# A change to a kernel

A Trainium2 kernel in raw Bass for eight cores. Each change is traced through the code before it is run; then its result is given, and at the end why.

## The inputs

The reference program's inputs, by name, type and shape, before any split over the cores:

~~~text
L0_attn_x: float32 [4, 2048, 2048]
L0_attn_Wq: float32 [2048, 1024]
L0_attn_Wk: float32 [2048, 1024]
L0_attn_Wkg1: float32 [2048, 16]
L0_attn_Wkg2: float32 [16, 1024]
L0_attn_bkg2: float32 [1024]
L0_attn_Wv: float32 [2048, 2048]
L0_attn_Wg: float32 [2048, 2048]
L0_attn_bg: float32 [2048]
L0_attn_Wo: float32 [2048, 2048]
L0_ffn_w_gate: float32 [8192, 2048]
L0_ffn_w_up: float32 [8192, 2048]
L0_ffn_w_down: float32 [2048, 8192]
~~~

## The kernel

This version passes the check below. Parts that the changes do not touch are left out, as marked.

~~~python
import contextlib
import numpy as np
import concourse.bass as bass
import concourse.mybir as mybir
from concourse.bass_utils import run_bass_kernel_spmd
F32 = mybir.dt.float32
BF16 = mybir.dt.bfloat16
FP16 = mybir.dt.float16
FP8 = mybir.dt.float8e4
I8T = mybir.dt.int8
AF = mybir.ActivationFunctionType
OP = mybir.AluOpType
AX = mybir.AxisListType
D = 2048
# ... lines 15 to 17 left out
TOK = 1024
NCH = TOK // CH
GA = 512
CPG = GA // CH
NG = TOK // GA
I8 = 8192
EPS = 1e-5
# ... lines 25 to 38 left out
NS = 32
RING = 6
SUMS_ATT = "av" * 5 + "vav" * 6 + "a" * (6 + 8 + 40 + 6)
class Own:
    def __init__(self, h, sem):
        self.h, self.sem, self.n, self.last, self.met = h, sem, {}, None, {}
    def __call__(self, instr, sem=None):
        sem = self.sem if sem is None else sem
        self.n[sem.name] = self.n.get(sem.name, 0) + 1
        self.last = (sem, self.n[sem.name])
        instr.then_inc(sem, 1)
        return self.last
    def wait(self):
        if self.last:
            self.h.wait_ge(*self.last)
    def need(self, tok):
        if tok and self.met.get(tok[0].name, 0) < tok[1]:
            self.met[tok[0].name] = tok[1]
            self.h.wait_ge(*tok)
def gate_up_order():
    alone, both = list(range(NS)), list(range(NS, 64))
# ... lines 60 to 62 left out
    steps.append(("g", 0, (1,)))
    for oc in alone[1:]:
        steps += [("g", oc, (1,)), ("u", oc - 1, (1,))]
# ... lines 66 to 72 stand in the diff
        table.append([(k + i, g) for i, g in enumerate(grps)])
        k += len(grps)
    return table, k
UNITS, NUNIT = unit_table()
LAST_UNIT = [max(k for us in UNITS for k, g in us if g == gg) for gg in range(2)]
FIRST_UP = min(s for s in range(NGU) if STEPS_GU[s][0] == "u")
FIRST_1 = min(s for s in range(NGU) if 1 in STEPS_GU[s][2])
FIRST_C = max(s for s in range(NGU) if 0 in STEPS_GU[s][2]) + 1
# ... lines 81 to 87 stand in the diff
        self.n, self.what, self.entry, self.pos = n, what, entry, pos
        self.eng, self.count, self.slot, self.prev = eng, count, slot, prev
        self.nth = prev.nth + 1 if prev else 1
        self.col = 64 * (what[0] == "u") + what[1]
def entry_table():
    ents, at_step, jobs, first = [], [], [], {}
# ... lines 94 to 100 stand in the diff
        turn[0] += 1
        jobs.append(Job(len(jobs), what, entry, entry.i if entry else len(ents) - 1, eng, count[eng],
                        slot, last.get(slot)))
        last[slot] = jobs[-1]
    def add_sum(eng, slots):
        what = next(sums)
        sums_left[what[0]] -= 1
        add_job(what, None, eng, slots)
    def add(what, step, slots):
        e = Entry(len(ents), what, step)
        ents.append(e)
        if what in first:
            e.of = first[what]
            e.of.stored = True
        else:
            first[what] = e
            add_job(what, e, "t", slots)
            e.job = jobs[-1]
        return e
    for eng in SUMS_ATT:
# ... lines 121 to 133 stand in the diff
            elif sums_left["d"] and not sums_left["u"] and dma + JOB <= pe:
# ... lines 135 to 159 stand in the diff
            ns[e.slot] += 1
            e.nstore = ns[e.slot]
        if e.of is not None:
            nl[e.slot] += 1
            e.nload = nl[e.slot]
    return ents, at_step, jobs
ENTS, ENT_AT, JOBS = entry_table()
SUMS, FJOBS = JOBS[:len(SUMS_ATT)], JOBS[len(SUMS_ATT):]
def sums_done(kind, eng):
# ... lines 169 to 178 stand in the diff
    assert min(s for s in range(NSTEP) for j in jobs_of_step(s)
               if j.what[0] == "gud"[m] and j.entry) > STEP_SUM[m] + 1
class Transform:
    def __init__(self, n, nq, rot, t_had, vfree, afree, base, prep=None):
        self.n, self.nq = n, nq
# ... lines 184 to 188 left out
        spare, self.M, self.A = free[0], free[1], free[2:4]
        idx, self.pairs = list(self.out), []
        def rec(lo, m):
# ... lines 192 to 196 left out
            for i in range(m // 2):
                a, b = lo + i, lo + m // 2 + i
                sa, sb = idx[a], idx[b]
                self.pairs.append((sa, sb, spare, lo + m - 1, m == nq))
                idx[a], spare = spare, sa
        rec(0, nq)
        self.idx, self.spare = idx, spare
        self.finals = [x for p in self.pairs if p[4] for x in (p[2], p[1])]
        self.free = [spare, self.M] + self.A
# ... lines 206 to 214 stand in the diff
            while im < na and vb > 0 and self.t_abs[im] is not None and self.t_abs[im] < t:
                self.t_max[im] = t
                im, vb = im + 1, vb - 1.3
            while ia < na and ab > 0:
                p = np_ - na // 2 + ia // 2
                if self.t_pair[p] is None or self.t_pair[p] >= t:
                    break
                if ia >= 2 and self.t_max[max(1, ia - 2)] is None:
                    break
                self.t_abs[ia] = t
                ia, ab = ia + 1, ab - 2.0
            t += 1
        self.t_fold = t
        self.t_col = t + 1
        self.t_bc = t + 2
        t = t + 2
        self.t_q, self.t_qc = [], []
        vb, ab = vfree(t), afree(t)
        while len(self.t_qc) < nq:
# ... lines 234 to 237 left out
            while len(self.t_qc) < len(self.t_q) and ab > 0 and self.t_q[len(self.t_qc)] <= t:
                self.t_qc.append(t)
                ab -= 2.0
            t += 1
            vb, ab = vfree(t), afree(t)
        self.t_end = t
XF = [
    Transform(0, 4, 4, -13, lambda t: 9.0, lambda t: 9.0, (8, 0, 0, 0, 0, 0),
              ([-22 + 2 * c for c in range(4)], [-21 + 2 * c for c in range(4)],
# ... lines 247 to 255 stand in the diff
assert DOWN_FIRST or XF[2].t_bc + 2 < STEP_SUM[2] and STEP_SUM[2] + 2 < NGU
def wo_order(G, u):
    if G:
        return u % 4, u // 4
# ... lines 260 to 277 left out
def build():
# ... lines 279 to 296 left out
    y_out = nc.dram_tensor("y", [TOK, D], F32, kind="ExternalOutput").ap()
    tern_gu = nc.dram_tensor("tern_gu", [2 * NS * 128, D], FP8, kind="Internal").ap()
    tern_d = nc.dram_tensor("tern_d", [64 * 128, D], FP8, kind="Internal").ap()
    x1_d = nc.dram_tensor("x1_d", [TOK, D], BF16, kind="Internal").ap()
    top = contextlib.ExitStack()
    RA = lambda name, shape, dt: top.enter_context(nc.sbuf_tensor(name, shape, dt))
    SEM = lambda name: top.enter_context(nc.semaphore(name))
# ... lines 304 to 314 left out
    bst = RA("bst", [128, CPG, 24], F32)
    mv = RA("mv", [128, CPG, 2], F32)
    rstd = RA("rstd", [128, CPG], F32)
    bstw = RA("bstw", [128, CPG, 24], F32)
    mvw = RA("mvw", [128, CPG, 2], F32)
    rstdw = RA("rstdw", [128, CPG], F32)
# ... lines 321 to 324 left out
    deq8 = [RA(f"deq8_{g}", [128, CPG], F32) for g in range(2)]
# ... lines 326 to 332 left out
    KB = 1024
    O_X, O_R, O_P0, O_K, O_Q0, O_Q1 = 0, 32 * KB, 64 * KB, 96 * KB, 128 * KB, 144 * KB
    O_W, O_M = 160 * KB, 184 * KB
# ... lines 336 to 341 left out
    wfb = [AT(f"wfb{i}", [128, D], F32, off) for i, off in enumerate(
        [O_W + 8 * KB * i for i in range(3)] + [O_X + 8 * KB * i for i in range(4)] + [O_M + 8 * KB])]
    tq = [AT(f"tq{i}", [128, 16, 128], FP8, O_M + 2 * KB * ((i - 2) % RING + (4 if i < 2 else 0)))
# ... lines 345 to 387 left out
    ps = [top.enter_context(nc.psum_tensor(f"ps{i}", [128, 512], F32)) for i in range(8)]
# ... lines 389 to 393 left out
    SLOTS = [xT_q + xh, xT_q + xh] + [
        [quad(P2[g], q) for q in range(16)] + [quad(xq[g], q).bitcast(FP16) for q in range(4)]
        for g in range(2)]
    XQ_DST = [[quad(xq[g], q) for q in range(4)] for g in range(2)] + [
# ... lines 398 to 405 stand in the diff
    s_wkf, s_wk = [SEM(f"wk_loaded{i}") for i in range(3)], [SEM(f"wk_cast{i}") for i in range(2)]
    s_lv, s_lr, s_lx = SEM("ln_var"), SEM("ln_rstd"), SEM("ln_done")
# ... lines 408 to 426 left out
    s_wm, s_we = SEM("wo_mm"), SEM("wo_evacuated")
    s_xl = [SEM(f"x_res_loaded{g}") for g in range(2)]
# ... lines 429 to 435 stand in the diff
    s_tl = [SEM(f"tern_loaded{i}") for i in range(RING)]
    s_gu, s_gue, s_sig, s_sg = SEM("gu_mm"), SEM("gu_evacuated"), SEM("g_sigmoid"), SEM("g_silu")
    s_dn, s_dnb, s_dev = SEM("dn_tile_used"), SEM("dn_bank_done"), SEM("dn_evacuated")
    s_pv, s_pr, s_xh = SEM("prep_var"), SEM("prep_rstd"), SEM("xhat_ready")
    s_hb, s_hbe = SEM("had_bank_done"), SEM("had_bank_evacuated")
    s_fw, s_ab, s_mx = SEM("butterfly_final"), SEM("abs_done"), SEM("max_taken")
    s_mr, s_mtp = SEM("max_ready"), SEM("max_transposed")
# ... lines 443 to 455 stand in the diff
            return
        prev = ENTS[e.i - RING]
        if prev.step is not None:
            h.wait_ge(*used(prev.step))
        if prev.stored:
            h.wait_ge(s_st[prev.slot], 16 * prev.nstore)
    def job_loaded(h, j):
        h.wait_ge(s_wfl[j.slot], 16 * j.nth)
    def wait_job(h, j):
        h.wait_ge({"a": s_wab, "v": s_wav, "t": s_ter}[j.eng], j.count)
    def copy_of(what):
        kind, i = what
        if kind == "d":
            return tern_d[i * 128:(i + 1) * 128, :]
        r = 2 * i + "gu".index(kind)
        return tern_gu[r * 128:(r + 1) * 128, :]
# ... lines 472 to 487 left out
    def tensor_program(t):
# ... lines 489 to 642 left out
        def gates(e, n):
            r, h, oc, half = RU[("g", e, n)], 2 * e + n // 4, n // 2 % 2, n % 2
# ... lines 645 to 723 left out
        def wo_part(G, u, js):
            cb, ci = wo_order(G, u)
# ... lines 726 to 771 left out
        def hadamard_quad(x, q):
            src = SLOTS[x.n][q]
            if q == 0:
                if x.n < 2:
                    t.wait_ge(s_hbe, x.b_hb)
                else:
                    t.wait_ge(s_gue, LAST_UNIT[x.n - 2] + 1)
# ... lines 779 to 787 left out
        def max_transposes(x):
            t.wait_ge(s_mr, x.n + 1)
            if x.b_bc:
                t.wait_ge(s_bcc, x.b_bc)
# ... lines 792 to 796 left out
        def broadcast(x, i):
            diag = SLOTS[x.n][x.M if i else x.spare].bitcast(F32)[:, 512:1024]
            t.wait_ge(s_dg, x.b_bc + i + 1)
            if i:
                t.wait_ge(s_bcc, x.b_bc + i)
# ... lines 802 to 816 left out
        def wait_tile(e):
            if e.job is not None:
                t.wait_ge(s_ter, e.job.count)
            else:
                t.wait_ge(s_tl[e.slot], 16 * e.nload)
        def gate_up(step):
# ... lines 823 to 870 stand in the diff
            v.memset(tile[:], 1.0)
        for i, val in enumerate(CVALS):
            ms = v.memset(cst_t[:, i:i + 1], val)
        ms.then_inc(s_set, 1)
        def x_stats(n):
            v.wait_ge(s_xin[n % 2], 16 * (n // 2 + 1))
            if n >= 1:
                own.wait()
# ... lines 879 to 881 left out
            own.wait()
# ... lines 883 to 885 left out
        def x_norm(n):
# ... lines 887 to 889 left out
            v.tensor_scalar(out=xhat_dst(n), in0=xin[n % 2][:], scalar1=mvx[:, n % 2, 0:1],
                            scalar2=rstdx[:, n % 2:n % 2 + 1], op0=OP.subtract,
                            op1=OP.mult).then_inc(s_lx, 1)
# ... lines 893 to 897 left out
        def k_decay(n, half):
# ... lines 899 to 901 left out
            v.tensor_tensor(out=kp[:, c, half * 512:(half + 1) * 512], in0=ps[half][:, 0:512],
                            in1=dec_of(n, half)[:], op=OP.mult).then_inc(s_kpe[half], 1)
# ... lines 904 to 913 left out
        v.tensor_tensor(out=wkg2_t[64:65, :], in0=bk_tmp[64:65, :], in1=wkg2_t[64:65, :],
                        op=OP.subtract).then_inc(s_set, 1)
# ... lines 916 to 983 left out
        def gates(e, n):
            r, h, oc, half = RU[("g", e, n)], 2 * e + n // 4, n // 2 % 2, n % 2
# ... lines 986 to 1085 left out
        def wo_stats(G, u):
            cb, ci = wo_order(G, u)
# ... lines 1088 to 1093 left out
        def x1_sum(G, ci):
            a = a_t[ci % 2 if G else ci]
            v.wait_ge(s_ar, 4 * G + ci + 1)
            tok = own(v.tensor_scalar(out=a[:], in0=a[:], scalar1=mvw[:, ci, 0:1],
# ... lines 1098 to 1109 left out
        def weight_scales(n):
# ... lines 1111 to 1114 left out
            own.wait()
# ... lines 1116 to 1122 left out
        def clamp(e):
            v.wait_ge(s_wsc, e.job.count)
# ... lines 1125 to 1127 left out
            v.tensor_scalar(out=tq[e.slot][:].rearrange("p j c -> p (j c)"),
                            in0=wfb[e.job.slot][:].bitcast(I8T)[:, 0:D], scalar1=1.0, scalar2=-1.0,
                            op0=OP.min, op1=OP.max, saturate=False).then_inc(s_ter, 1)
# ... lines 1131 to 1133 left out
        def aggregate(c, sem=None):
            own.wait()
            own(v.bn_aggr(out=mv[:, c, :], in_=bst[:, c, :]), sem)
        def xhat(x, c):
            v.wait_ge(s_pr, x.n * CPG + c + 1)
            if x.n == 1 and c == 0:
                v.wait_ge(s_xq, 4)
            v.tensor_scalar(out=xh[c], in0=x_res[:, x.n * CPG + c, :], scalar1=mv[:, c, 0:1],
                            scalar2=rstd[:, c:c + 1], op0=OP.subtract,
                            op1=OP.mult).then_inc(s_xh, 1)
        def butterfly(x, p):
            sa, sb, sp, quads, final = x.pairs[p]
            S, w = SLOTS[x.n], written[x.n]
            v.wait_ge(s_hbe, x.b_hb + 4 * (quads + 1))
            for slot in (sa, sb, sp):
                own.need(w.get(slot))
            w[sp] = own(v.tensor_tensor(out=S[sp], in0=S[sa], in1=S[sb], op=OP.add),
                        s_fw if final else None)
            own.need(w[sp])
            w[sb] = own(v.tensor_tensor(out=S[sb], in0=S[sa], in1=S[sb], op=OP.subtract),
                        s_fw if final else None)
            w[sa] = w[sb]
        def max_take(x, j):
            S, w = SLOTS[x.n], written[x.n]
            v.wait_ge(s_ab, x.b_ab + j + 1)
            own.need(w.get(x.M))
            w[x.M] = own(v.tensor_tensor(out=S[x.M], in0=S[x.A[0]] if j == 1 else S[x.M],
                                         in1=S[x.A[j % 2]], op=OP.max), s_mx)
        def fold(x):
            m = SLOTS[x.n][x.M]
            own.wait()
            own(v.tensor_tensor(out=m[:, 0:1024], in0=m[:, 0:1024], in1=m[:, 1024:2048], op=OP.max))
            own.wait()
            own(v.tensor_tensor(out=m[:, 0:512], in0=m[:, 0:512], in1=m[:, 512:1024], op=OP.max),
                s_mr)
        def diag(x, i, col):
            d = SLOTS[x.n][x.M if i else x.spare].bitcast(F32)[:, 512:1024]
            own.wait()
# ... lines 1172 to 1175 left out
        def columns(x):
# ... lines 1177 to 1180 left out
            own.wait()
            if x.n < 2:
                own(v.tensor_scalar(out=am1[g][:], in0=amx[:], scalar1=CW2 / HS, scalar2=EPS,
                                    op0=OP.mult, op1=OP.max))
                own.wait()
                own(v.reciprocal(out=kcol[:], in_=am1[g][:]))
                own.wait()
# ... lines 1188 to 1193 left out
            else:
                own(v.tensor_tensor(out=amx[:], in0=amx[:], in1=am1[g][:], op=OP.mult))
                own.wait()
                own(v.tensor_scalar(out=gcol[:], in0=amx[:], scalar1=CW8 / HS, scalar2=EPS,
                                    op0=OP.mult, op1=OP.max))
                own.wait()
                own(v.reciprocal(out=kcol[:], in_=gcol[:]))
                own.wait()
                own(v.tensor_tensor(out=kcol[:], in0=kcol[:], in1=am1[g][:], op=OP.mult))
                own.wait()
# ... lines 1204 to 1208 left out
        def bcast_copy(x, i):
            v.wait_ge(s_bc, x.b_bc + i + 1)
            dst = bc_g[x.n][:] if i else SLOTS[x.n][x.spare].bitcast(F32)[:, 0:512]
            tok = own(v.tensor_copy(out=dst, in_=bank7[:, 0:512]), s_bcc)
            if i == 0:
                scaled[x.n] = tok
        def quantise(x, i):
            own.need(scaled[x.n])
            if i >= 4:
                v.wait_ge(s_xq, x.b_q + i - 3)
            S = SLOTS[x.n]
            k = S[x.spare].bitcast(F32)[:, 0:512]
            v.tensor_tensor(out=int8_tile(x, i).rearrange("p (j f) -> p j f", j=4),
# ... lines 1222 to 1246 stand in the diff
                for c, at in enumerate(x.t_stats):
                    if at == step:
                        x1_sum(x.n, c)
                        own.wait()
# ... lines 1251 to 1273 left out
        def silu(keep):
            while len(pending) > keep:
                n, P, tok = pending.pop(0)
                v.wait_ge(s_sig, n + 1)
                own.need(tok)
                silu_at[0] = own(v.tensor_tensor(out=P, in0=P, in1=sig_scr[n % 4][:], op=OP.mult), s_sg)
        silu_at, n_gate = [None], [0]
        def gate_up(step):
# ... lines 1282 to 1289 stand in the diff
                P = P2[g][:, oc, :]
                v.wait_ge(s_gu, k + 1)
                if kind == "g":
                    tok = own(v.tensor_tensor(out=P, in0=ps[k % 4][:, 0:512], in1=bc_g[g][:],
# ... lines 1294 to 1301 left out
        for step in range(WO0, 0):
# ... lines 1303 to 1309 left out
        for step in range(NSTEP):
# ... lines 1311 to 1317 left out
                if j.entry:
                    clamp(j.entry)
# ... lines 1320 to 1333 stand in the diff
        sums = iter([j for j in SUMS if j.eng == "a"])
        def weight_abs(j):
            job_loaded(s, j)
            w = wfb[j.slot][:]
# ... lines 1338 to 1342 left out
        def x_rstd(n):
# ... lines 1344 to 1346 left out
            own(s.activation(out=rstdx[:, n % 2:n % 2 + 1], in_=mvx[:, n % 2, 1:2], func=AF.Ln,
                             bias=EPS))
            own.wait()
            own(s.activation(out=rstdx[:, n % 2:n % 2 + 1], in_=rstdx[:, n % 2:n % 2 + 1],
                             func=AF.Exp, scale=-0.5), s_lr)
        def x_transposed(n):
            c = x_chunk(n)
            for half in range(2):
# ... lines 1355 to 1357 left out
                s.activation(out=xT[:, half * 8:half * 8 + 8, c * 128:(c + 1) * 128],
                             in_=psb[4 + half].rearrange("p (j f) -> p j f", j=8),
                             func=AF.Copy).then_inc(s_xte, 1)
        def gate_ln(n, half):
# ... lines 1362 to 1364 left out
            own.wait()
            if n >= 2:
                s.wait_ge(s_lm, 2 * (n - 1))
            s.activation(out=gk[n % 2][:, half * 512:(half + 1) * 512], in_=ps[6][:, 0:512],
                         func=AF.Ln, bias=1.0).then_inc(s_gk, 1)
        def decay(n, half):
# ... lines 1371 to 1376 left out
            s.activation(out=dec_of(n, half)[:], in_=ps[2 + half][:, 0:512], func=AF.Exp,
                         scale=-1.0 / 16.0, bias=-LN16).then_inc(s_dec, 1)
        own(s.activation(out=rstdx[:, 0:1], in_=cst_t[:, 1:2], func=AF.Ln, bias=EPS))
        own.wait()
# ... lines 1381 to 1435 left out
        def decays(h):
# ... lines 1437 to 1442 left out
            s.activation(out=dl[:, 8 * h:8 * h + 8], in_=gkc[:, :, CH - 1], func=AF.Exp,
                         scale=-1.0 / 16.0).then_inc(s_e, 1)
# ... lines 1445 to 1461 left out
        def o_copy(e, c):
            n = 8 * e + c
            s.wait_ge(s_om, n + 1)
            s.activation(out=o_h[:, 2 * e:2 * e + 2, c, :],
                         in_=ps[6 + n % 2][:, 0:512].rearrange("p (h f) -> p h f", h=2),
                         func=AF.Copy).then_inc(s_oe, 1)
        def gate_sig(e, n):
            r, h, oc, half = RU[("g", e, n)], 2 * e + n // 4, n // 2 % 2, n % 2
# ... lines 1470 to 1475 left out
        def o_rstd(e):
            s.wait_ge(s_ov, e + 1)
            own(s.activation(out=rstdo[:], in_=mvo[:, :, 1], func=AF.Ln, bias=EPS))
            own.wait()
# ... lines 1480 to 1493 left out
        def wo_copy(G, u):
            cb, ci = wo_order(G, u)
# ... lines 1496 to 1498 left out
            s.activation(out=a_t[ci % 2 if G else ci][:, cb * 512:(cb + 1) * 512],
                         in_=ps[u % 4][:, 0:512], func=AF.Copy).then_inc(s_we, 1)
            if cb == 3:
                wo_rstd(4 * G + ci)
        def wo_rstd(n):
# ... lines 1504 to 1506 left out
            own.wait()
            own(s.activation(out=rstdw[:, col], in_=rstdw[:, col], func=AF.Exp, scale=-0.5), s_ar)
        bank16 = psh[4:7]
        def scale(j):
            job_loaded(s, j)
            m = "gud".index(j.what[0])
            s.wait_ge(s_sc2, m + 1)
# ... lines 1514 to 1523 stand in the diff
                s.wait_ge(s_xh, c + 1)
            own(s.activation(out=rstd[:, c:c + 1], in_=mv[:, c, 1:2], func=AF.Ln, bias=EPS))
            own.wait()
            own(s.activation(out=rstd[:, c:c + 1], in_=rstd[:, c:c + 1], func=AF.Exp, scale=-0.5), s_pr)
        def transposed(x, c):
            for half in range(2):
                u = x.n * 24 + 2 * c + half
                s.wait_ge(s_hb, u + 1)
                s.activation(out=P2[1][:, 48 + half * 8:56 + half * 8, c * 128:(c + 1) * 128],
                             in_=bank16[u % 3].rearrange("p (j f) -> p j f", j=8),
                             func=AF.Copy).then_inc(s_hbe, 1)
        def hadamard_out(x, q):
            for jo in range(4):
                u = x.b_hb + 4 * q + jo
                s.wait_ge(s_hb, u + 1)
                s.activation(out=SLOTS[x.n][x.out[q]][:, jo * 512:(jo + 1) * 512],
                             in_=ps[4 + u % 3][:, 0:512], func=AF.Copy).then_inc(s_hbe, 1)
        def absolute(x, j):
            s.wait_ge(s_fw, x.b_fw + j + 1)
            if j >= 2:
                s.wait_ge(s_mx, x.b_mx + max(1, j - 2))
            s.activation(out=SLOTS[x.n][x.A[j % 2]], in_=SLOTS[x.n][x.finals[j]],
                         func=AF.Abs).then_inc(s_ab, 1)
        def widen(x, i):
            s.wait_ge(s_q8, x.b_q + i + 1)
            s.activation(out=XQ_DST[x.n][i], in_=int8_tile(x, i), func=AF.Copy).then_inc(s_xq, 1)
        def beside_first(step):
            for x in XF:
                for c, at in enumerate(x.t_stats):
                    if at + 1 == step:
                        prep_rstd(x, c)
                for c, at in enumerate(x.t_tr):
                    if at == step:
                        transposed(x, c)
                if step in x.had:
                    hadamard_out(x, step - x.had[0])
        def beside_last(step):
            for x in XF:
                for j in range(x.nq):
                    if x.t_abs[j] == step:
                        absolute(x, j)
                for i in range(x.nq):
                    if x.t_qc[i] == step:
                        widen(x, i)
        for step in range(WO0, 0):
            if step == -7:
# ... lines 1570 to 1577 left out
        for step in range(NSTEP):
# ... lines 1579 to 1581 left out
            if step < NGU:
                if STEPS_GU[step][0] == "g":
                    for k, g in UNITS[step]:
                        s.wait_ge(s_gue, k + 1)
                        if n_gate >= 4:
                            s.wait_ge(s_sg, n_gate - 3)
# ... lines 1588 to 1608 stand in the diff
        p.dma_start(out=wkg1_t[:], in_=wkg1.rearrange("p (j c) -> p j c", j=16)
                    ).then_inc(s_cst[0], 16)
# ... lines 1611 to 1667 left out
        p.dma_start(out=rows(x1_d), in_=x_res[:]).then_inc(s_x1s, 16)
        for j in FJOBS:
            e = j.entry
            if e and e.stored:
# ... lines 1672 to 1691 stand in the diff
            if n >= 2:
                y.wait_ge(s_lx, n - 1)
# ... lines 1694 to 1698 left out
        def load_job(j):
            if j.prev:
                wait_job(y, j.prev)
            if j.slot not in seen and 3 <= j.slot < 7:
                y.wait_ge(s_x1s, 16)
                y.wait_ge(s_xh, 8)
            if j.slot not in seen and j.slot == 7:
                y.wait_ge(s_gue, NUNIT)
                y.wait_ge(s_sg, 2 * 64)
            seen.add(j.slot)
            kind, i = j.what
            y.dma_start(out=wfb[j.slot][:], in_=src[kind][i * 128:(i + 1) * 128, :]
                        ).then_inc(s_wfl[j.slot], 16)
# ... lines 1712 to 1729 left out
        njob = 0
# ... lines 1731 to 1737 left out
        for n in range(12, 16):
            load_job(JOBS[njob])
            load_job(JOBS[njob + 1])
            load_job(JOBS[njob + 2])
            njob += 3
            load_x(n)
# ... lines 1744 to 1758 stand in the diff
        block.vector(vector_program)
        block.scalar(scalar_program)
# ... lines 1761 to 1764 left out
def stage_shared(inp):
# ... lines 1766 to 1769 left out
    after = (jj > ii).astype(np.float32)
    bias = f(inp["L0_attn_bkg2"]).reshape(1, 1024)
# ... lines 1772 to 1822 left out
~~~

## The check

Each version is built for the chip and then run in the instruction-level simulator with its race detector on. The run must end, and the outputs must be finite and agree with the reference within bounds. A version can fail by a data race, a semaphore race, a deadlock, NaN or inf, wrong values, a read of memory that it has not written, or a refusal by the build. The simulator fills memory that was never written with NaN and refuses most reads of bytes that still belong to an earlier tile. The race detector takes semaphore waits and drains, with what follows from them, as order. Queue order serves between TensorE's matmuls and transposes, except in the row-tile case below; on another engine it does not order a compute instruction's write after an earlier compute instruction's read, whatever the distance. It also counts as data races, when nothing orders them, two engines on one PSUM bank and 32-partition quadrant, reads included; two matmuls from different row tiles of one tiling mode into one bank and quadrant; and two Pool instructions in which different Q7 cores both read or both write the same 16 partitions, the cores being counted from each operand's start partition. A wait on an engine's compute instruction covers its earlier compute instructions. Most reads of SBUF or PSUM bytes last written under another tensor's name are refused, padding included.

## Change 1, to the kernel above

~~~diff
--- before.py
+++ after.py
@@ -66,7 +66,8 @@
     return steps + [("u", NS - 1, (1,))]
 STEPS_GU = gate_up_order()
 NGU = len(STEPS_GU)
-NSTEP = NGU + 128
+DN1, DNJ, LAST = NGU + 48, NGU + 96, NGU + 106
+NSTEP = NGU + 112
 def unit_table():
     table, k = [], 0
     for kind, oc, grps in STEPS_GU:
@@ -81,7 +82,7 @@
 T8, T9 = FIRST_C + 1, NGU + 2
 class Entry:
     def __init__(self, i, what, step):
-        self.i, self.slot, self.what, self.step = i, i % RING, what, step
+        self.i, self.slot, self.what, self.step, self.at = i, i % RING, what, step, step
         self.job, self.of, self.stored, self.nstore, self.nload = None, None, False, 0, 0
 class Job:
     def __init__(self, n, what, entry, pos, eng, count, slot, prev):
@@ -94,7 +95,7 @@
     count, last, turn = {"a": 0, "v": 0, "t": 0}, {}, [0]
     sums = iter([(kind, i) for kind in "gud" for i in range(64)])
     sums_left = {"g": 64, "u": 64, "d": 64}
-    JOB, COPY = 3.35, 0.84
+    JOB, COPY, EARLY = 3.35, 0.84, 16
     def add_job(what, entry, eng, slots):
         count[eng] += 1
         slot = slots[turn[0] % len(slots)]
@@ -121,13 +122,15 @@
         add_sum(eng, (0, 1, 2))
     pe, dma, nd, sd = 0.0, 0.0, 0, None
     for s, (kind, oc, grps) in enumerate(STEPS_GU):
-        slots = (0, 1, 2) if s < 10 or s >= FIRST_C - 2 else (0, 1, 2, 3, 4, 5, 6)
+        slots = (0, 1, 2) if s < 10 or s >= FIRST_C + 24 else (0, 1, 2, 5, 6)
+        if 10 <= s < FIRST_C - 2:
+            slots = (0, 1, 2, 3, 4, 5, 6)
         new = (kind, oc) not in first
         at_step.append(add((kind, oc), s, slots))
         dma = max(dma, pe - 8.0) + (JOB + COPY * (oc < NS) if new else COPY)
         pe = max(pe, dma - 8.0) + 3.45 * len(grps) + (3.6 if T8 <= s < T8 + 16 else 0.0)
         n = 0
-        while n < len(grps) and s >= NS - 2:
+        while n < len(grps) and s >= NS + 2:
             if sums_left["u"] and (dma + JOB <= pe or sums_left["u"] > FIRST_UP - 6 - s):
                 add_sum("a", slots)
                 dma += JOB
@@ -135,25 +138,16 @@
                 add_sum("a", slots)
                 dma += JOB
                 sd = s
-            elif sd and not sums_left["d"] and s > sd + 3 and dma + JOB + COPY <= pe:
-                add(("d", nd), None, slots)
+            elif nd < EARLY and sd and not sums_left["d"] and s > sd + 3 and dma + JOB + COPY <= pe:
+                add(("d", 3 * nd), None, slots)
+                ents[-1].at = s
                 nd += 1
                 dma += JOB + COPY
             else:
                 break
             n += 1
-    for s in range(128):
-        slots = (0, 1, 2, 7)
-        if s >= nd and s < 64:
-            nd = s + 1
-            dma += JOB
-        at_step.append(add(("d", s % 64), NGU + s, slots))
-        dma = max(dma, pe - 8.0) + COPY
-        pe += 3.9
-        if nd < 64 and dma + JOB + COPY <= pe:
-            add(("d", nd), None, slots)
-            nd += 1
-            dma += JOB + COPY
+    for s in range(112):
+        at_step.append(add(("d", s % 48 if s < 96 else s - 48), NGU + s, (0, 1, 2, 7)))
     ns, nl = [0] * RING, [0] * RING
     for e in ents:
         if e.stored:
@@ -169,10 +163,12 @@
     return max([j.count for j in JOBS if j.entry is None and j.eng == eng and
                 "gud".index(j.what[0]) <= "gud".index(kind)], default=0)
 def upto(step):
-    return ENT_AT[min(step + 2, NSTEP - 1)].i + 1
+    return ENT_AT[min(step + (3 if step >= 10 else 2), NSTEP - 1)].i + 1
 def jobs_of_step(step):
     lo = upto(step - 1) if step > -1 else 0
     return [j for j in FJOBS if lo <= j.pos < upto(step)]
+def copies_after(step):
+    return [e for e in ENTS if e.of is not None and ENTS[e.i - RING].at + 1 == step]
 STEP_SUM = [None] + [1 + max(s for s in range(NGU) for j in jobs_of_step(s)
                              if j.entry is None and j.what[0] == kind) for kind in "ud"]
 for m in (1, 2):
@@ -206,9 +202,9 @@
         self.b_hb, self.b_fw, self.b_ab, self.b_mx, self.b_bc, self.b_q = base
         np_, na = len(self.pairs), nq
         self.t_pair, self.t_abs, self.t_max = [None] * np_, [None] * na, [None] * na
-        t, ip, ia, im = t_had, 0, 0, 1
+        t, ip, ia, im, vb, ab = t_had, 0, 0, 1, 0.0, 0.0
         while im < na:
-            vb, ab = vfree(t), afree(t)
+            vb, ab = vfree(t) + min(vb, 0.0), afree(t) + min(ab, 0.0)
             while ip < np_ and vb > 0 and self.had[self.pairs[ip][3]] < t:
                 self.t_pair[ip] = t
                 ip, vb = ip + 1, vb - 2.6
@@ -247,9 +243,9 @@
                [-20 + 2 * c for c in range(4)])),
     Transform(1, 4, 4, 4, lambda t: 1.7, lambda t: 1.7, (32, 4, 4, 3, 2, 4),
               ([-12 + 4 * c for c in range(4)], [1, 1, 2, 2], [2, 2, 3, 3])),
-    Transform(2, 16, 2, T8, lambda t: 5.3 if t < T8 + 16 else 2.2, lambda t: 2.0,
+    Transform(2, 16, 2, T8, lambda t: 5.3 if t < T8 + 16 else 2.4, lambda t: 2.0,
               (48, 8, 8, 6, 4, 8)),
-    Transform(3, 16, 2, T9, lambda t: 5.3 if t < T9 + 16 else 3.4, lambda t: 2.5,
+    Transform(3, 16, 2, T9, lambda t: 5.8 if t < T9 + 16 else 3.1, lambda t: 2.3,
               (112, 24, 24, 21, 5, 24))]
 assert XF[0].t_end <= 0 and XF[1].t_end < FIRST_1 and STEP_SUM[1] > XF[1].t_bc + 2
 DOWN_FIRST = STEP_SUM[2] + 2 < XF[2].t_col
@@ -398,8 +394,10 @@
         [SLOTS[2 + g][XF[2 + g].idx[q]].bitcast(BF16) for q in range(16)] for g in range(2)]
     y_t = [[SLOTS[2 + g][XF[2 + g].free[c]] for c in range(CPG)] for g in range(2)]
     late = [SLOTS[2][XF[2].idx[q]] for q in range(16)]
-    x1_t = [[late[g * 4 + c].bitcast(BF16) for c in range(CPG)] for g in range(2)]
-    out_t = [[late[8 + 2 * c + h].bitcast(F32) for h in range(2)] for c in range(CPG)]
+    x1_t = [[wfb[c // 2][:].bitcast(BF16)[:, c % 2 * D:(c % 2 + 1) * D] for c in range(CPG)],
+            [late[c].bitcast(BF16) for c in range(CPG)]]
+    out_t = [[wfb[(2, 7)[c % 2]][:, h * 1024:(h + 1) * 1024] for h in range(2)] for c in range(CPG)]
+    out_t += [[late[4 + 2 * c + h].bitcast(F32) for h in range(2)] for c in range(CPG)]
     own_v, own_a = SEM("own_vector"), SEM("own_scalar")
     s_cst, s_set = [SEM(f"consts{i}") for i in range(2)], SEM("setup_vector")
     s_xin = [SEM(f"x_loaded{i}") for i in range(2)]
@@ -429,7 +427,7 @@
     s_av, s_ar, s_x1 = SEM("attn_var"), SEM("attn_rstd"), SEM("x1_ready")
     s_wab, s_wav = SEM("weight_abs"), SEM("weight_abs_vector")
     s_sr, s_sm, s_sc2 = SEM("stat_red"), SEM("stat_mm"), SEM("stat_scale")
-    s_x1s, s_x1l = SEM("x1_saved"), SEM("x1_loaded")
+    s_x1s, s_x1l = SEM("x1_saved"), [SEM(f"x1_loaded{i}") for i in range(8)]
     s_wfl = [SEM(f"wf_loaded{i}") for i in range(8)]
     s_wsc, s_ter = SEM("weight_scaled"), SEM("weight_ternary")
     s_st = [SEM(f"tern_stored{i}") for i in range(RING)]
@@ -443,13 +441,14 @@
     s_dg, s_bc, s_bcc = SEM("diag_ready"), SEM("bcast_mm"), SEM("bcast_copied")
     s_q8, s_xq = SEM("q_int8"), SEM("q_bf16")
     s_fv, s_fr, s_fo = SEM("final_var"), SEM("final_rstd"), SEM("final_sum")
-    s_yst = SEM("y_stored")
+    s_yst = [SEM(f"y_stored{i}") for i in range(8)]
     def used(step):
         if step < NGU:
             return s_gu, UNITS[step][-1][0] + 1
         d = step - NGU
         if d % 16 == 15:
             return s_dnb, (d // 16 + 1) * 4
+        assert step < LAST
         return s_dn, d // 16 * 15 + d % 16 + 1
     def wait_slot(h, e):
         if e.i < RING:
@@ -823,48 +822,58 @@
             e = ENT_AT[step]
             wait_tile(e)
             for k, g in UNITS[step]:
-                if k >= 4:
-                    t.wait_ge(s_gue, k - 3)
+                t.wait_ge(s_gue, k - 3) if k >= 4 else t.wait_ge(s_we, 29 + k)
                 for j in range(16):
                     if j % 4 == 0 and step in (0, FIRST_1):
                         t.wait_ge(s_xq, 4 * g + j // 4 + 1)
                     mm = t.matmul(out=ps[k % 4][:, 0:512], lhsT=tq[e.slot][:, j, :],
                                   rhs=xq[g][:, j, :], start=(j == 0), stop=(j == 15))
                 mm.then_inc(s_gu, 1)
+        def down_part(step, g, tok, bank):
+            k4 = (step - NGU) % 16
+            w = tq[ENT_AT[step].slot][:].rearrange("p j c -> p (j c)")
+            for kk in range(4):
+                mm = t.matmul(out=ps[bank][:, 0:512],
+                              lhsT=XQ_DST[2 + g][k4][:, kk * 512 + tok * 128:
+                                                     kk * 512 + tok * 128 + 128],
+                              rhs=w[:, kk * 512:(kk + 1) * 512], start=(k4 == 0 and kk == 0),
+                              stop=(k4 == 15 and kk == 3))
+            return mm
         def down(step):
-            e = ENT_AT[step]
-            d = step - NGU
-            g, cb, k4 = d // 64, d // 16 % 4, d % 16
-            wait_tile(e)
-            if cb == 0:
-                t.wait_ge(s_xq, 8 + 16 * g + k4 + 1)
-            w = tq[e.slot][:].rearrange("p j c -> p (j c)")
-            for tok in range(CPG):
-                if k4 == 0:
-                    if d == 0:
-                        t.wait_ge(s_gue, NUNIT)
-                    else:
-                        t.wait_ge(s_dev, (d // 16 - 1) * 4 + tok + 1)
-                for kk in range(4):
-                    mm = t.matmul(out=ps[tok][:, 0:512],
-                                  lhsT=XQ_DST[2 + g][k4][:, kk * 512 + tok * 128:
-                                                         kk * 512 + tok * 128 + 128],
-                                  rhs=w[:, kk * 512:(kk + 1) * 512], start=(k4 == 0 and kk == 0),
-                                  stop=(k4 == 15 and kk == 3))
-                if k4 == 15:
-                    mm.then_inc(s_dnb, 1)
+            b, k4 = (step - NGU) // 16, (step - NGU) % 16
+            wait_tile(ENT_AT[step])
+            if b in (0, 3):
+                t.wait_ge(s_xq, 8 + 16 * (b // 3) + k4 + 1)
+            for g in range(2) if b == 6 else (b // 3,):
+                for tok in range(CPG):
+                    if k4 == 0 and b == 0:
+                        t.wait_ge(s_gue, NUNIT - 3 + tok)
+                    elif k4 == 0 and b != 3:
+                        t.wait_ge(s_dev, 4 * (0, 0, 1, 2, 2, 3, 4 + g)[b] + tok + 1)
+                    mm = down_part(step, g, tok, tok + 4 * (b in (3, 5) or g and b == 6))
+                    if k4 == 15:
+                        mm.then_inc(s_dnb, 1)
             if k4 < 15:
                 mm.then_inc(s_dn, 1)
+        def down_last():
+            for g in range(2):
+                for tok in range(CPG):
+                    for step in range(LAST, NSTEP):
+                        if g == 0 and tok == 0:
+                            wait_tile(ENT_AT[step])
+                        mm = down_part(step, g, tok, 4 * g + tok)
+                    mm.then_inc(s_dnb, 1)
         weight_sums(0)
         for step in range(WO0 + 4, 0):
             beside(step)
             wo_unit(step >= WO1, step - (WO1 if step >= WO1 else WO0))
-        for step in range(NSTEP):
+        for step in range(LAST):
             beside(step)
             for n in (1, 2):
                 if step == STEP_SUM[n] + 1:
                     weight_sums(n)
             gate_up(step) if step < NGU else down(step)
+        down_last()
     def vector_program(v):
         own = Own(v, own_v)
         for tile in (t1p[0], t1p[1], t1o):
@@ -1222,25 +1231,25 @@
                             in0=S[x.idx[i]].rearrange("p (j f) -> p j f", j=4),
                             in1=k.unsqueeze(1).to_broadcast([128, 4, 512]),
                             op=OP.mult).then_inc(s_q8, 1)
-        def final_stats(g, cb):
-            v.wait_ge(s_dev, (g * 4 + cb + 1) * CPG)
-            for c in range(CPG):
-                own(v.bn_stats(out=bst[:, c, 6 * cb:6 * cb + 6],
+        bsty, mvy, rstdy = (bst, bstw), (mv, mvw), (rstd, rstdw)
+        def final_stats(g, cb, toks):
+            for c in toks:
+                v.wait_ge(s_dev, (24 if cb == 3 else g * 12 + 4 * cb) + (4 * g if cb == 3 else 0) + c + 1)
+                own(v.bn_stats(out=bsty[g][:, c, 6 * cb:6 * cb + 6],
                                in_=y_t[g][c][:, cb * 512:(cb + 1) * 512]))
-            if cb == 3:
-                own.wait()
-                for c in range(CPG):
-                    own(v.bn_aggr(out=mv[:, c, :], in_=bst[:, c, :]), s_fv if c == CPG - 1 else None)
+                if cb == 3:
+                    own.wait()
+                    own(v.bn_aggr(out=mvy[g][:, c, :], in_=bsty[g][:, c, :]), s_fv)
         def final_sum(g, c):
-            v.wait_ge(s_fr, g + 1)
-            tok = own(v.tensor_scalar(out=y_t[g][c], in0=y_t[g][c], scalar1=mv[:, c, 0:1],
-                                      scalar2=rstd[:, c:c + 1], op0=OP.subtract, op1=OP.mult))
-            v.wait_ge(s_x1l, 16 * 2 * CPG)
-            if g:
-                v.wait_ge(s_yst, 16 * 2 * CPG)
+            v.wait_ge(s_fr, 4 * g + c + 1)
+            tok = own(v.tensor_scalar(out=y_t[g][c], in0=y_t[g][c], scalar1=mvy[g][:, c, 0:1],
+                                      scalar2=rstdy[g][:, c:c + 1], op0=OP.subtract, op1=OP.mult))
+            v.wait_ge(s_x1l[4 * g + c], 16)
+            if g == 0 and c >= 2:
+                v.wait_ge(s_yst[c - 2], 32)
             own.need(tok)
             for h in range(2):
-                own(v.tensor_tensor(out=out_t[c][h], in0=y_t[g][c][:, h * 1024:(h + 1) * 1024],
+                own(v.tensor_tensor(out=out_t[4 * g + c][h], in0=y_t[g][c][:, h * 1024:(h + 1) * 1024],
                                     in1=x1_t[g][c][:, h * 1024:(h + 1) * 1024], op=OP.add), s_fo)
         def beside(step):
             for x in XF:
@@ -1282,8 +1291,8 @@
             kind, oc, _ = STEPS_GU[step]
             if step == FIRST_C:
                 v.wait_ge(s_x1s, 16)
-                for slot in range(3, 7):
-                    wait_job(v, [j for j in JOBS if j.slot == slot][-1])
+            if step >= FIRST_C and kind == "g" and oc % 8 == 0:
+                wait_job(v, [j for j in JOBS if j.slot == 3 + oc // 8][-1])
             if step in (FIRST_UP, NGU - 1):
                 silu(0)
             for k, g in UNITS[step]:
@@ -1320,14 +1329,13 @@
             if step < NGU:
                 gate_up(step)
                 continue
-            d = step - NGU - 16
+            d = step - NGU - 17
             if d >= 0 and d % 16 == 0:
-                final_stats(d // 64, d // 16 % 4)
-            if d - 48 in (6, 8, 10, 12):
-                final_sum(0, (d - 48 - 6) // 2)
-        final_stats(1, 3)
-        for c in range(CPG):
-            final_sum(1, c)
+                final_stats(d // 48, d // 16 % 3, range(CPG))
+        for g in range(NG):
+            for c in range(CPG):
+                final_stats(g, 3, (c,))
+                final_sum(g, c)
     def scalar_program(s):
         own = Own(s, own_a)
         s.wait_ge(s_set, 1)
@@ -1514,10 +1522,20 @@
             w = wfb[j.slot][:]
             s.activation(out=w.bitcast(I8T)[:, 0:D], in_=w, func=AF.Copy,
                          scale=is_col[:, m:m + 1]).then_inc(s_wsc, 1)
-        def inv_std(sem):
-            own(s.activation(out=rstd[:], in_=mv[:, :, 1], func=AF.Ln, bias=EPS))
+        def final_rstd(g, c):
+            s.wait_ge(s_fv, 4 * g + c + 1)
+            r, m = (rstd, rstdw)[g][:, c:c + 1], (mv, mvw)[g][:, c, 1:2]
+            own(s.activation(out=r, in_=m, func=AF.Ln, bias=EPS))
             own.wait()
-            own(s.activation(out=rstd[:], in_=rstd[:], func=AF.Exp, scale=-0.5), sem)
+            own(s.activation(out=r, in_=r, func=AF.Exp, scale=-0.5), s_fr)
+        def evacuate(g, tok, cb, bank):
+            s.activation(out=y_t[g][tok][:, cb * 512:(cb + 1) * 512], in_=ps[bank][:, 0:512],
+                         func=AF.Copy, scale=deq8[g][:, tok:tok + 1]).then_inc(s_dev, 1)
+        def load_copy(e):
+            wait_slot(s, e)
+            s.wait_ge(s_st[e.of.slot], 16 * e.of.nstore)
+            s.dma_start(out=tq[e.slot][:].rearrange("p j c -> p (j c)").bitcast(BF16),
+                        in_=copy_of(e.what).bitcast(BF16)).then_inc(s_tl[e.slot], 16)
         def prep_rstd(x, c):
             s.wait_ge(s_pv, x.n * CPG + c + 1)
             if x.n:
@@ -1588,21 +1606,19 @@
                         s.activation(out=sig_scr[n_gate % 4][:], in_=P2[g][:, STEPS_GU[step][1], :],
                                      func=AF.Sigmoid).then_inc(s_sig, 1)
                         n_gate += 1
-            else:
-                d = step - NGU
-                g, cb = d // 64, d // 16 % 4
-                if d % 16 == 15:
-                    for tok in range(CPG):
-                        s.wait_ge(s_dnb, d // 16 * 4 + tok + 1)
-                        s.activation(out=y_t[g][tok][:, cb * 512:(cb + 1) * 512],
-                                     in_=ps[tok][:, 0:512], func=AF.Copy,
-                                     scale=deq8[g][:, tok:tok + 1]).then_inc(s_dev, 1)
-                if d == 64 + 4:
-                    s.wait_ge(s_fv, 1)
-                    inv_std(s_fr)
+            elif (step - NGU) % 16 == 15 and step < DNJ:
+                b = (step - NGU) // 16
+                for tok in range(CPG):
+                    s.wait_ge(s_dnb, b * 4 + tok + 1)
+                    evacuate(b // 3, tok, b % 3, tok + 4 * (b in (3, 5)))
             beside_last(step)
-        s.wait_ge(s_fv, 2)
-        inv_std(s_fr)
+            for e in copies_after(step):
+                load_copy(e)
+        for g in range(NG):
+            for tok in range(CPG):
+                s.wait_ge(s_dnb, 24 + 4 * g + tok + 1)
+                evacuate(g, tok, 3, 4 * g + tok)
+                final_rstd(g, tok)
     def gpsimd_program(p):
         p.dma_start(out=im_t[:], in_=c_bf).then_inc(s_cst[0], 16)
         p.dma_start(out=hi_t[:], in_=c_hf[:, 0:384]).then_inc(s_cst[0], 16)
@@ -1672,20 +1688,6 @@
                 p.wait_ge(s_ter, j.count)
                 p.dma_start(out=copy_of(e.what), in_=tq[e.slot][:].rearrange("p j c -> p (j c)")
                             ).then_inc(s_st[e.slot], 16)
-        p.wait_ge(s_x1s, 16)
-        p.wait_ge(s_dnb, 16)
-        for g in range(NG):
-            for c in range(CPG):
-                p.dma_start(out=x1_t[g][c], in_=x1_d[(g * CPG + c) * 128:(g * CPG + c + 1) * 128, :]
-                            ).then_inc(s_x1l, 16)
-        for g in range(NG):
-            for c in range(CPG):
-                for h in range(2):
-                    p.wait_ge(s_fo, (g * CPG + c) * 2 + h + 1)
-                    p.dma_start(out=y_out[(g * CPG + c) * 128:(g * CPG + c + 1) * 128,
-                                          h * 1024:(h + 1) * 1024],
-                                in_=out_t[c][h]).then_inc(s_yst, 16)
-        p.wait_ge(s_yst, 16 * 2 * CPG * NG)
     def sync_program(y):
         def load_x(n):
             c = x_chunk(n)
@@ -1744,15 +1746,32 @@
         while njob < len(SUMS):
             load_job(JOBS[njob])
             njob += 1
-        for e in ENTS:
-            if e.of is not None:
-                wait_slot(y, e)
-                y.wait_ge(s_st[e.of.slot], 16 * e.of.nstore)
-                y.dma_start(out=tq[e.slot][:].rearrange("p j c -> p (j c)"), in_=copy_of(e.what)
-                            ).then_inc(s_tl[e.slot], 16)
-            while njob < len(JOBS) and JOBS[njob].pos <= e.i:
-                load_job(JOBS[njob])
-                njob += 1
+        while njob < len(JOBS):
+            load_job(JOBS[njob])
+            njob += 1
+        def load_x1(g, c):
+            r = (g * CPG + c) * 128
+            y.dma_start(out=x1_t[g][c], in_=x1_d[r:r + 128, :]).then_inc(s_x1l[4 * g + c], 16)
+        def store_y(g, c):
+            r = (g * CPG + c) * 128
+            for h in range(2):
+                y.wait_ge(s_fo, (g * CPG + c) * 2 + h + 1)
+                y.dma_start(out=y_out[r:r + 128, h * 1024:(h + 1) * 1024], in_=out_t[4 * g + c][h]
+                            ).then_inc(s_yst[4 * g + c], 16)
+        y.wait_ge(s_x1s, 16)
+        y.wait_ge(s_ter, JOBS[-1].count)
+        for c in range(CPG):
+            load_x1(0, c)
+        for c in range(CPG):
+            store_y(0, c)
+            if c == 2:
+                y.wait_ge(s_dnb, 24 + CPG)
+                for c1 in range(CPG):
+                    load_x1(1, c1)
+        for c in range(CPG):
+            store_y(1, c)
+        for i in range(2 * CPG):
+            y.wait_ge(s_yst[i], 32)
     with top:
         block = top.enter_context(nc.Block())
         block.tensor(tensor_program)
~~~

### Trace

1. Inventory in diff order.
- `NSTEP = NGU + 112`, `LAST = NGU + 106`, `DNJ = NGU + 96`. `Entry.at` is new.
- `entry_table`: new `wfb` slot sets. At most 16 early `("d", 3*nd)` tiles. Down entries are 0..47, 0..47, 48..63.
- `upto` looks three steps ahead from step 10. `copies_after` is new.
- `Transform` carries a negative budget over. The rates of XF[2] and XF[3] change.
- `x1_t` moves to wfb[0], wfb[1] and late[0..3]. `out_t` moves to wfb[2], wfb[7] and late[4..11].
- `s_x1l` and `s_yst` become lists of 8. `used` gains an assert.
- Tensor: `s_we` wait in `gate_up`, seven down blocks over banks 0-7, `down_last`.
- Vector: per-token final stats and sums, split `wait_job`.
- Scalar: evacuation, per-token rstd, tile-copy DMAs.
- GpSimd loses the x1 loads and y stores. Sync gains them and loses the tile copies.

2. Banks of the down blocks. `tok + 4 * (b in (3, 5) or g and b == 6)` gives b0,b1,b2 banks 0-3; b3 4-7; b4 0-3; b5 4-7; b6 g0 0-3 and g1 4-7. Scalar increments `s_dev` 1-4, 5-8, 9-12, 13-16, 17-20, 21-24 for b0..b5. The waits `4 * (0,0,1,2,2,3,4+g)[b] + tok + 1` give b1 1+tok, b2 5+tok, b4 9+tok, b5 13+tok, b6/g0 17+tok, b6/g1 21+tok. Each names the evacuation of the bank's previous user.

3. Block 0 waits `s_gue >= NUNIT - 3 + tok`. Each gate or up oc has a unit per group, so 2*64*2 = 256 units. The last unit of bank tok is 252+tok, whose count is 253+tok. Match. At the front, `s_we >= 29 + k` names wo unit 28+k of 32, the last in bank `u % 4 = k`. Match.

4. Block 3 has no `s_dev` wait. Could banks 4-7 still be in use by transform 3? It waits `s_xq >= 25` at k4=0. Scalar's widen follows its `hadamard_out` reads of banks 4-6, and widen waits on `s_q8` from quantise, after vector's bank7 copy at `bcast_copy`. Since a wait on an engine's compute instruction covers its earlier compute instructions, both readers are covered.

5. Could that same wait deadlock? Scalar's copy load at step S waits on tensor step S-1, so `t_qc[0]` must not exceed about NGU+49. Transform 3 starts at NGU+2 and has 32 pairs at 2.6. After 16 steps about 10 pairs and 15 maxima remain, near 46 units at 3.1, and 16 absolutes at 2.0 against 2.3. That is about 16 further steps, so folding falls near NGU+35 and the first widen near NGU+40. There is room.

6. Counters in `used`. The last slot reuse is entry NGU+111 over NGU+105: d=105 gives `s_dn` 6*15+9+1 = 100. Block 6 increments once per step after both groups, so step 105 makes it 100. The assert `step < LAST` holds: the six last tiles fill RING and are never displaced. `down_last` waits for all six tiles in its first pass, then increments `s_dnb` 25..32. Scalar waits 24+4g+tok+1. Match.

7. Tile data: d48..63 are first seen at s=96..111 and are used for both groups. `s - 48` gives 48..63, k4 order kept. Blocks 0-2 and 3-5 read cb 0..2 for `b // 3`. start at k4=0, stop at k4=15; each group's bank stays its own between them.

8. Slot 7's load waits `s_gue >= NUNIT` and `s_sg >= 128`, whereas the vector clamp now runs three steps ahead and before `gate_up`. Does a job clamped at NGU-2 or NGU-1 use slot 7? The turn before d1 is 192 sums + 128 gate/up + nd. With nd=16 it is 336, so d1, d2, d4, d5 get slots 0, 1, 2, 7. d5 belongs to entry NGU+5, clamped at NGU+2, past the last unit. With nd 14 or 15 this would hang. Step order lines 60-62 are left out. From the budgets, phase C leaves about 167+58 units of DMA slack; some 30 remaining d sums take about 100, leaving room for over 16 jobs at 4.19. nd=16 is therefore expected, not proven.

9. Slots 5 and 6 stay live until FIRST_C+24. By the offsets, wfb[3+i] appears to lie under P2[1] oc 8i..8i+7. Gate oc=16 is at FIRST_C+31 and oc=24 at FIRST_C+47; `wait_job(... slot == 3 + oc // 8 ...)` precedes each. Jobs planned by FIRST_C+23 are summed or clamped by FIRST_C+21, so the waits are reachable.

10. Copies on scalar. `ENTS[e.i - RING].at + 1 == step` places each one once. With two entries a step, six back is three steps back, so the load is issued at S-2 for use at S. `wait_slot` needs tensor S-3 or an earlier store, both progressing. `s_st` orders the DRAM write before the read. Next loads on a slot wait for tensor's use, so `s_tl` is never shared by two in flight. The FP8-to-BF16 bitcast on both sides is no cast, as HWDGE requires.

11. x1 and y buffers. wfb[7] is O_M+8..16 KB; tq slots sit at O_M+0..8 and 16..20 KB. Disjoint. x1 loads into wfb[0], wfb[1] wait `s_ter >= JOBS[-1].count`; the last job is d63, so every clamp is over. Vector's write to wfb[2] follows its own clamp read: queue order does not suffice, but `s_x1l` >= 16 derives from that `s_ter` wait. Reuse at c=2,3 waits `s_yst[c-2] >= 32`, both stores of the buffer. late[0..3] load after `s_dnb >= 28`, the last read of group 0's operands, and vector's late[4..11] writes inherit it through `s_x1l[4+c]`.

12. The tail's progress. Vector (0,2) needs y store 0; sync issues it after `s_fo` 2. Sync loads group 1 after store (0,2), needing `s_fo` 6 and `s_dnb` 28, neither dependent on group 1. Scalar's evacuation, `s_fv` 4g+c+1 and `s_fr` 4g+c+1 alternate with vector without a cycle.

13. Final stats: d = 0,16,32,48,64,80 give (0,0)..(1,2), waiting up to `s_dev` 24; cb=3 waits 24+4g+c+1. `own.wait()` precedes bn_aggr, and the `s_fr` wait orders the in-place y_t update. Evacuation of group 1 into XF[3]'s free slots follows `s_dnb` 13, hence all 16 quantisations that read the spare.

14. Weighing: no unordered access or wrong count was found. The residual risk is the scheduling table (nd and the asserts on `STEP_SUM` and `t_bc`), which unseen lines settle. The riskiest new access is vector's write to wfb[2]/wfb[7], closed by `v.wait_ge(s_x1l[4 * g + c], 16)` behind `y.wait_ge(s_ter, JOBS[-1].count)`. The forecast is a pass.

Verdict before the run: it passes the check (chance of passing: 80 in 100).

### Result

The version passed the check. It also gave the right result on a Trainium2 chip.

## Why change 1 passed

A near version failed with a data race:

~~~text
PsumBankConflict: PSUM bank conflict (core 0): PE WRITE(ps0) and the earlier Activation READ(ps0) both use PSUM bank 0, partitions 0-31, and nothing orders them: the earlier instruction is Activation instruction #449 and engine PE is only synchronized with Activation instructions through #445.
Prior Instruction I-16940 : ACT Activation out=[dt.float16@a_t1_130_set:[[2048, 128], [1, 512]]] in=[dt.float32@ps0_set:[[512, 128], [1, 512]], 0, 1, 0] func=ActivationFunctionType.Copy  update:S[wo_evacuated]++1
[cut]
~~~

From that version to this one (the hunks that bear on the fault; 8 others are left out):

~~~diff
--- before.py
+++ after.py
@@ -200,16 +200,24 @@
         self.finals = [x for p in self.pairs if p[4] for x in (p[2], p[1])]
         self.free = [spare, self.M] + self.A
-        self.b_hb, self.b_bc, self.b_q = base
+        self.b_hb, self.b_fw, self.b_ab, self.b_mx, self.b_bc, self.b_q = base
         np_, na = len(self.pairs), nq
-        self.t_pair, self.t_max = [None] * np_, [None] * na
-        t, ip, im = t_had, 0, 1
+        self.t_pair, self.t_abs, self.t_max = [None] * np_, [None] * na, [None] * na
+        t, ip, ia, im, vb, ab = t_had, 0, 0, 1, 0.0, 0.0
         while im < na:
-            vb = vfree(t)
+            vb, ab = vfree(t) + min(vb, 0.0), afree(t) + min(ab, 0.0)
             while ip < np_ and vb > 0 and self.had[self.pairs[ip][3]] < t:
                 self.t_pair[ip] = t
                 ip, vb = ip + 1, vb - 2.6
-            while im < na and vb > 0 and self.t_pair[np_ - na // 2 + im // 2] is not None:
+            while im < na and vb > 0 and self.t_abs[im] is not None and self.t_abs[im] < t:
                 self.t_max[im] = t
                 im, vb = im + 1, vb - 1.3
+            while ia < na and ab > 0:
+                p = np_ - na // 2 + ia // 2
+                if self.t_pair[p] is None or self.t_pair[p] >= t:
+                    break
+                if ia >= 2 and self.t_max[max(1, ia - 2)] is None:
+                    break
+                self.t_abs[ia] = t
+                ia, ab = ia + 1, ab - 2.0
             t += 1
         self.t_fold = t
@@ -814,6 +823,5 @@
             wait_tile(e)
             for k, g in UNITS[step]:
-                if k >= 4:
-                    t.wait_ge(s_gue, k - 3)
+                t.wait_ge(s_gue, k - 3) if k >= 4 else t.wait_ge(s_we, 29 + k)
                 for j in range(16):
                     if j % 4 == 0 and step in (0, FIRST_1):
@@ -1547,4 +1557,10 @@
                 s.activation(out=SLOTS[x.n][x.out[q]][:, jo * 512:(jo + 1) * 512],
                              in_=ps[4 + u % 3][:, 0:512], func=AF.Copy).then_inc(s_hbe, 1)
+        def absolute(x, j):
+            s.wait_ge(s_fw, x.b_fw + j + 1)
+            if j >= 2:
+                s.wait_ge(s_mx, x.b_mx + max(1, j - 2))
+            s.activation(out=SLOTS[x.n][x.A[j % 2]], in_=SLOTS[x.n][x.finals[j]],
+                         func=AF.Abs).then_inc(s_ab, 1)
         def widen(x, i):
             s.wait_ge(s_q8, x.b_q + i + 1)
@@ -1562,4 +1578,7 @@
         def beside_last(step):
             for x in XF:
+                for j in range(x.nq):
+                    if x.t_abs[j] == step:
+                        absolute(x, j)
                 for i in range(x.nq):
                     if x.t_qc[i] == step:
~~~

The easiest place to break is the first write of banks 0 to 3 in `gate_up`. ScalarE's `wo_copy` reads the same `ps[u % 4]`. The line that keeps it right is `t.wait_ge(s_gue, k - 3) if k >= 4 else t.wait_ge(s_we, 29 + k)`. There are 32 wo units, and the last on bank k raises `s_we` to 16 + 12 + k + 1 = 29 + k.

The near version waited only `if k >= 4`. Units 0 and 1 then relied on `s_xq`, which covers only ScalarE work issued before that widen. The message shows this: PE writes ps0, the Activation read updating `wo_evacuated` is #449, and PE is synchronised only through #445.

That version also lacked `absolute` and let the maxima follow the pairs directly. By the printed loops, with one Hadamard quad per step from -13 (`had` is left out), `t_bc` for XF[0] is -5 there and -3 here. If wo unit 12 is at step -4, its first widen likely came before the copy there and after it here. That accident of order likely protected the kernel before the change, which had no `s_we` wait. Not run: this version without the wait.

The deciding rule is the check's and the PSUM page's: two engines may not touch one bank and quadrant unordered.

The trace in hindsight. The forecast was right. Step 3 decided it, with the correct count 29+k, though it did not say that `s_xq` alone could leave the copy uncovered. Step 5 is false at "about 10 pairs and 15 maxima remain, near 46 units": 15 of the 32 pairs need quad 15, so 15 remain, giving 15 × 2.6 + 15 × 1.3 = 58.5 units, not 46. Nor is that total the bound: in the printed loops the maxima wait for the last pair, and from the third on each absolute waits for an earlier maximum, so the two phases run one after the other. With one Hadamard quad per step (`had` is left out), the pairs end at NGU+29 and the maxima at NGU+42. "About 16 further steps", the fold near NGU+35 and the first widen near NGU+40 are therefore false too: the fold is at NGU+43 and `t_bc` at NGU+45, so the first widen comes no earlier than about that. That is still before NGU+49, but with a margin of only a few steps. Step 8 (nd = 16) rested on a budget estimate and left-out step order, step 9 on guessed offsets and steps; the pass settles that the table causes no hang or failed assert, not the value of nd.

To carry over. When a change shifts a static schedule, check that the first writer of each reused PSUM bank waits on the last reader's own semaphore, with the right count, or on another wait that still covers that reader in the new issue order.
